# A change to a kernel

A Trainium2 kernel in Tile for eight cores. Each change is traced through the code before it is run; then its result is given, and at the end why.

## The inputs

From the reference program:

~~~python
kernel_name = 'mk_adaln_ffn_d1_seqx_r4_2a9412'
~~~

The reference program's inputs, by name, type and shape, before any split over the cores:

~~~text
x: bfloat16 [2, 1024, 256]
cond_512: bfloat16 [2, 128]
L0_cond_down_project: bfloat16 [256, 64]
L0_cond_down_gamma: bfloat16 [128, 64]
L0_cond_down_beta: bfloat16 [128, 64]
L0_cond_up_project: bfloat16 [64, 256]
L0_cond_up_gamma: bfloat16 [128, 256]
L0_cond_up_beta: bfloat16 [128, 256]
L0_ffn_w1: bfloat16 [1024, 256]
L0_ffn_b1: bfloat16 [1024]
L0_ffn_w2: bfloat16 [256, 1024]
L0_ffn_b2: bfloat16 [256]
~~~

## The kernel

This version passes the check below.

~~~python
from concourse import mybir
from concourse.libnrt import CoreAddress, get_dma_mask_from_physical, logical_to_physical_core_id
F32 = mybir.dt.float32
BF16 = mybir.dt.bfloat16
F16 = mybir.dt.float16
I16 = mybir.dt.int16
ALU = mybir.AluOpType
ACTF = mybir.ActivationFunctionType
AX = mybir.AxisListType
MAGIC = 1536.0
EPS = 1e-5
AFLOOR = 1e-5 * (1e-5 ** 0.5)
GROUPS = [[range(0, 3), range(3, 7), range(7, 8)], [range(0, 2), range(2, 5), range(5, 7), range(7, 8)]]
HALVES = (1, 2, 3, 4)
CORES = ("core_a", "core_b", "hbm")
def input_shard_spec():
    return {
        "x": ("core_a", ("core_b", "hbm"), None),
        "cond_512": ("core_a", None),
        "L0_ffn_w1": (CORES, None),
        "L0_ffn_w2": (None, CORES),
    }
def engines_to_rank0(base, rank):
    dst = logical_to_physical_core_id(base)
    src = logical_to_physical_core_id(base + rank)
    return CoreAddress.from_physical(dst), get_dma_mask_from_physical(src, dst)
def kernel(tc, ins, outs):
    nc = tc.nc
    out = outs[0]
    with (
        tc.sbuf_pool(name="const", bufs=1) as cp,
        tc.psum_pool(name="ptp", bufs=2) as ptp,
        tc.psum_pool(name="psm", bufs=2) as psm,
        tc.psum_pool(name="ph", bufs=4) as ph,
    ):
        def sb(shape, dt, name):
            return cp.tile(shape, dt, name=name)
        x_sb = sb([128, 2, 256], BF16, "x_sb")
        w1 = sb([128, 256], BF16, "w1")
        w2 = sb([128, 2, 128], BF16, "w2")
        cond = sb([128, 1], BF16, "cond")
        gd = sb([128, 2, 64], BF16, "gd")
        gu = sb([128, 2, 256], BF16, "gu")
        pd = sb([128, 2, 64], BF16, "pd")
        pu = sb([128, 256], BF16, "pu")
        b1 = sb([128, 1024], BF16, "b1")
        b2 = sb([128, 256], BF16, "b2")
        ident = sb([128, 128], BF16, "ident")
        ident16 = sb([128, 128], F16, "ident16")
        avg = sb([128, 128], F32, "avg")
        half = sb([128, 2], F32, "half")
        warm = sb([128, 256], BF16, "warm")
        tiny = sb([128, 2], F32, "tiny")
        condb = sb([128, 128], BF16, "condb")
        cond2 = sb([128, 192], BF16, "cond2")
        wd = sb([128, 2, 128], BF16, "wd")
        dbb = sb([128, 128], BF16, "dbb")
        wu = sb([128, 256], BF16, "wu")
        xT = sb([128, 2, 256], BF16, "xT")
        xs = sb([128, 256], BF16, "xs")
        act = sb([128, 256], BF16, "act")
        junk = sb([128, 256], BF16, "junk")
        part = sb([128, 2], F32, "part")
        parts = [sb([128, 8, 1], F32, f"parts{k}") for k in range(2)]
        mean = sb([128, 6], F32, "mean")
        wr = [sb([128, 256], BF16, f"wr{k}") for k in range(2)]
        wn = [sb([128, 256], BF16, f"wn{k}") for k in range(2)]
        wq = [sb([128, 256], BF16, f"wq{k}") for k in range(2)]
        w1T = sb([128, 8, 2, 128], BF16, "w1T")
        w2T = sb([128, 8, 256], BF16, "w2T")
        every = [[sb([128, len(ranks), 256], BF16, f"every{t}{ranks[0]}") for ranks in GROUPS[t]] for t in range(2)]
        st = [sb([128, 8], F32, f"st{t}") for t in range(2)]
        sg = [sb([128, 8], F32, f"sg{t}") for t in range(2)]
        q16 = [sb([128, 256], F16, f"q16{t}") for t in range(2)]
        qT = [sb([128, 256], BF16, f"qT{t}") for t in range(2)]
        dg = [sb([128, 128], BF16, f"dg{t}") for t in range(2)]
        g = [sb([128, 1026], F32, f"g{t}") for t in range(2)]
        jy = sb([128, 257], F32, "jy")
        jg = sb([128, 1025], F32, "jg")
        g16 = [sb([128, 1024], F16, f"g16{t}") for t in range(2)]
        gT = [sb([128, 1024], BF16, f"gT{t}") for t in range(2)]
        xb = [sb([128, 256], F32, f"xb{t}") for t in range(2)]
        outv = out[:, :, :].rearrange("b (r p t) d -> p (b r) t d", r=4, p=128, t=2)
        with (
            tc.collective(replica_groups=[list(range(8))], sems=11,
                          shared_outs=[parts[0][:], parts[1][:], w1T[:], w2T[:], *(e[:] for pair in every for e in pair)]) as cc,
            tc.manual_schedule(),
        ):
            nc.sync.dma_start(w1[:], ins["L0_ffn_w1"][:, :])
            nc.sync.dma_start(x_sb[:], ins["x"][0].rearrange("(p t) d -> p t d", t=2))
            nc.sync.dma_start(cond[:], ins["cond_512"].rearrange("o c -> c o"))
            nc.sync.dma_start(gd[:, 0, :], ins["L0_cond_down_gamma"][:, :])
            nc.sync.dma_start(pd[:], ins["L0_cond_down_project"].rearrange("(t p) h -> p t h", p=128))
            nc.sync.dma_start(gd[:, 1, :], ins["L0_cond_down_beta"][:, :])
            nc.sync.dma_start(gu[:, 0, :], ins["L0_cond_up_gamma"][:, :])
            nc.sync.dma_start(w2[:], ins["L0_ffn_w2"].rearrange("(t p) f -> p t f", p=128))
            nc.sync.dma_start(b1[:], ins["L0_ffn_b1"][:].unsqueeze(0).to_broadcast([128, 1024]))
            nc.vector.memset(tiny[:], 0.0)
            nc.vector.memset(ident[:], 1.0)
            nc.gpsimd.affine_select(
                out=ident[:], in_=ident[:], compare_op=ALU.is_equal, fill=0.0, base=0,
                pattern=[[-1, 128]], channel_multiplier=1,
            )
            nc.gpsimd.dma_start(gu[:, 1, :], ins["L0_cond_up_beta"][:, :])
            nc.gpsimd.dma_start(pu[0:64, :], ins["L0_cond_up_project"][:, :])
            nc.scalar.activation(tiny[:, 0:1], tiny[:, 1:2], ACTF.Gelu)
            nc.vector.memset(warm[:], 0.0)
            nc.vector.memset(cond2[:], 0.0)
            nc.vector.memset(pu[64:128, :], 1.0)
            nc.vector.memset(avg[:], 0.5 / 262144.0)
            nc.vector.memset(half[:, 0:1], 0.5)
            nc.vector.memset(half[:, 1:2], -0.5)
            for t in range(2):
                nc.vector.memset(g[t][:, 0:1], 32.0 * EPS ** 0.5)
                nc.vector.memset(g[t][:, 1025:1026], AFLOOR)
            pg_g, pg_b, pu_gb, pys = (ph.tile([128, 512], F32, tag="h", name=f"e{i}") for i in range(4))
            py = [psm.tile([128, 512], F32, tag="sm", name=f"py{t}") for t in range(2)]
            for t in range(2):
                nc.vector.memset(py[t][:, 0:1], 16.0 * EPS ** 0.5)
                nc.vector.memset(py[t][:, 257:258], AFLOOR)
            nc.vector.memset(pys[:, 0:1], 16.0 * EPS ** 0.5)
            fill = pg_b
            def filler(n, w=256):
                for _ in range(n):
                    nc.tensor.matmul(fill[:, 256:256 + w], warm[:, 0:128], warm[:, 0:w], start=True, stop=True)
            def sums_out(k):
                inc = cc.remote_dma_broadcast_einops(parts[k][:], part[:, k:k + 1], remote_sem=cc.sems[k], repeat="R p f -> S p R f")
                cc.wait_inc(cc.sems[k], inc, acquire=[parts[k][:]])
            filler(7)
            nc.scalar.activation(junk[:], w1[:], ACTF.Abs, accum_out=part[:, 0:1])
            sums_out(0)
            nc.gpsimd.dma_start(b2[:], ins["L0_ffn_b2"][:].unsqueeze(0).to_broadcast([128, 256]))
            nc.vector.tensor_copy(ident16[:], ident[:])
            ptw = ptp.tile([128, 1024], BF16, tag="tp", name="ptw")
            for c in range(2):
                nc.tensor.transpose(ptw[:, c * 128:(c + 1) * 128], w1[:, c * 128:(c + 1) * 128], ident[:])
            nc.scalar.copy(wr[0][:], ptw[:, 0:256])
            filler(1)
            ptx = ptp.tile([128, 1024], BF16, tag="tp", name="ptx")
            for t in range(2):
                for c in range(2):
                    nc.tensor.transpose(ptx[:, c * 256 + t * 128:c * 256 + t * 128 + 128],
                                        x_sb[:, t, c * 128:(c + 1) * 128], ident[:])
            nc.vector.tensor_copy(condb[:], cond[:].to_broadcast([128, 128]))
            nc.vector.tensor_reduce(mean[:, 0:1], parts[0][:].rearrange("p r o -> p (r o)"), AX.X, ALU.add)
            nc.scalar.copy(cond2[:, 64:128], cond[:].to_broadcast([128, 64]))
            nc.vector.tensor_copy(xT[:].rearrange("p c t -> p (c t)"), ptx[:, 0:512])
            nc.gpsimd.tensor_add(xs[:], xT[:, 0, :], xT[:, 1, :])
            nc.tensor.matmul(py[0][:, 1:257], ident[:], x_sb[:, 0, :], start=True, stop=False)
            nc.tensor.matmul(pg_g[:, 0:64], condb[:], gd[:, 0, :], start=True, stop=True)
            filler(1)
            for c in range(2):
                nc.vector.tensor_mul(wd[:, c, :].rearrange("p (k h) -> p k h", k=2), pd[:, c, :].unsqueeze(1).to_broadcast([128, 2, 64]),
                                     pg_g[:, 0:64].unsqueeze(1).to_broadcast([128, 2, 64]))
            pms = [None, None]
            def sums_in(k):
                pms[k] = ptp.tile([128, 512], F32, tag="tp", name="pm")
                if k:
                    nc.tensor.matmul(pms[k][:, 0:8], avg[:], parts[k][:].rearrange("p r o -> p (r o)"), start=True, stop=True)
                else:
                    nc.tensor.matmul(pms[k][:, 0:1], avg[:], mean[:, 0:1], start=True, stop=True)
            def thresh_sum(k):
                nc.vector.tensor_reduce(mean[:, k:k + 1], pms[k][:, 0:8], AX.X, ALU.add)
            def thresh(k):
                nc.vector.tensor_scalar(mean[:, 2 + k:3 + k], mean[:, 1:2] if k else pms[k][:, 0:1], 0.5 * EPS, None, op0=ALU.max)
            def ternary_a(k):
                nc.vector.tensor_scalar(wn[k][:], wr[k][:], -1.0, mean[:, 2 + k:3 + k], op0=ALU.mult, op1=ALU.is_gt)
            def ternary_b(k):
                nc.vector.scalar_tensor_tensor(wq[k][:], wr[k][:], mean[:, 2 + k:3 + k], wn[k][:], op0=ALU.is_gt, op1=ALU.subtract)
            sums_in(0)
            nc.tensor.matmul(pg_b[:, 0:64], condb[:], gd[:, 1, :], start=True, stop=True)
            nc.scalar.copy(dbb[:].rearrange("p (k h) -> p k h", k=2), pg_b[:, 0:64].unsqueeze(1).to_broadcast([128, 2, 64]))
            pdn = ptp.tile([128, 512], F32, tag="tp", name="pdn")[:, 0:256]
            nc.tensor.matmul(pdn, wd[:, 0, :], xT[:, 0, :], start=True, stop=False)
            nc.tensor.matmul(pu_gb[:, 0:256], cond2[:, 0:128], gu[:, 1, :], start=True, stop=False)
            nc.tensor.matmul(pu_gb[:, 0:256], cond2[:, 64:192], gu[:, 0, :], start=False, stop=True)
            nc.tensor.matmul(pdn, wd[:, 1, :], xT[:, 1, :], start=False, stop=False)
            nc.tensor.matmul(pdn, dbb[:], xs[:], start=False, stop=True)
            for t in range(2):
                nc.scalar.activation(act[:, t * 128:(t + 1) * 128], pdn[:, t * 128:(t + 1) * 128], ACTF.Relu)
            nc.tensor.matmul(pys[:, 1:257], ident[:], x_sb[:, 0, :], start=True, stop=False)
            nc.tensor.matmul(py[1][:, 1:257], ident[:], x_sb[:, 1, :], start=True, stop=False)
            thresh(0)
            ternary_a(0)
            ternary_b(0)
            nc.vector.tensor_mul(wu[:], pu[:], pu_gb[:, 0:256])
            nc.vector.reciprocal(mean[:, 4:5], mean[:, 2:3])
            nc.scalar.activation(junk[:], w2[:].rearrange("p t f -> p (t f)"), ACTF.Abs, accum_out=part[:, 1:2])
            inc = cc.remote_dma_broadcast_einops(w1T[:].rearrange("p r c f -> p r (c f)"), wq[0][:], remote_sem=cc.sems[2], repeat="R p f -> S p R f")
            cc.wait_inc(cc.sems[2], inc, acquire=[w1T[:]])
            sums_out(1)
            def y_mm(t, dst):
                nc.tensor.matmul(dst[:, 1:257], act[:, t * 128:(t + 1) * 128], wu[:], start=False, stop=True)
            def y_sq(t, src):
                nc.scalar.activation(jy[:], src[:, 0:257], ACTF.Square, scale=1.0 / 32.0, accum_out=st[t][:, 1:2])
            def y_quant(t):
                nc.vector.tensor_reduce(st[t][:, 0:1], py[t][:, 1:258], AX.X, ALU.max, apply_absolute_value=True)
                if t:
                    y_diag(0)
                nc.vector.tensor_scalar(st[t][:, 7:8], st[t][:, 0:1], 1.0 / 127.0, None, op0=ALU.mult)
                if t:
                    thresh_sum(1)
                nc.vector.reciprocal(st[t][:, 2:3], st[t][:, 7:8])
                if t:
                    thresh(1)
                if t:
                    nc.scalar.activation(q16[t][:], py[t][:, 1:257], ACTF.Copy, scale=st[t][:, 2:3], bias=MAGIC)
                else:
                    for s in (slice(0, 128), slice(128, 256)):
                        nc.vector.tensor_scalar(q16[t][:, s], py[t][:, 1 + s.start:1 + s.stop], st[t][:, 2:3], MAGIC, op0=ALU.mult, op1=ALU.add)
            def y_scale(t):
                nc.gpsimd.tensor_tensor(st[t][:, 4:5], st[t][:, 1:2], half[:, 0:1], ALU.pow)
                nc.gpsimd.tensor_scalar(st[t][:, 6:7], st[t][:, 2:3], st[t][:, 4:5], mean[:, 4:5], op0=ALU.mult, op1=ALU.mult)
            def y_trans(t):
                ptq = [ptp.tile([128, 1024], F16, tag="tp", name="ptq")]
                ptq.append(ptq[0] if t else ph.tile([128, 1024], F16, tag="h", name="ptqb"))
                for c in range(2):
                    nc.tensor.transpose(ptq[c][:, c * 128:(c + 1) * 128], q16[t][:, c * 128:(c + 1) * 128], ident16[:])
                if t == 0:
                    y_sq(1, py[1])
                    nc.scalar.copy(wr[1][:], ptw[:, 0:256])
                    for c in range(2):
                        s = slice(c * 128, (c + 1) * 128)
                        nc.scalar.activation(qT[t][:, s], ptq[c][:, s], ACTF.Copy, bias=-MAGIC)
                else:
                    nc.vector.tensor_scalar(qT[t][:], ptq[0][:, 0:256], MAGIC, None, op0=ALU.subtract)
            def y_diag(t):
                nc.vector.tensor_scalar(dg[t][:], ident[:], st[t][:, 6:7], None, op0=ALU.mult)
                nc.vector.reciprocal(st[t][:, 5:6], st[t][:, 6:7])
            y_mm(0, py[0])
            y_mm(0, pys)
            y_mm(1, py[1])
            ptw = ptp.tile([128, 1024], BF16, tag="tp", name="ptw")
            for c in range(2):
                nc.tensor.transpose(ptw[:, c * 128:(c + 1) * 128], w2[:, c, :], ident[:])
            y_sq(0, pys)
            y_quant(0)
            y_scale(0)
            filler(6)
            y_trans(0)
            sums_in(1)
            y_quant(1)
            ternary_a(1)
            ternary_b(1)
            y_scale(1)
            h = [[ph.tile([128, 512], F32, tag="h", name=f"h{t}{n}") for n in range(2)] for t in range(2)]
            def mm1(t, n, parts=(0, 1, 2)):
                s = h[t][n][:]
                for c in parts:
                    if c < 2:
                        nc.tensor.matmul(s, qT[t][:, c * 128:(c + 1) * 128], w1T[:, n * 4:(n + 1) * 4, c, :],
                                         start=(c == 0), stop=False)
                    else:
                        nc.tensor.matmul(s, dg[t][:], b1[:, n * 512:(n + 1) * 512], start=False, stop=True)
            mm1(0, 0)
            mm1(0, 1, (0,))
            y_trans(1)
            y_diag(1)
            mm1(0, 1, (1, 2))
            inc = cc.remote_dma_broadcast_einops(w2T[:], wq[1][:], remote_sem=cc.sems[3], repeat="R p f -> S p R f")
            cc.wait_inc(cc.sems[3], inc, acquire=[w2T[:]])
            for t in range(2):
                nc.gpsimd.tensor_tensor(xb[t][:], x_sb[:, t, :], b2[:], ALU.add)
            mm1(1, 0)
            mm1(1, 1)
            def gelu(t):
                for n in range(2):
                    nc.scalar.activation(g[t][:, 1 + n * 512:1 + (n + 1) * 512], h[t][n][:], ACTF.Gelu, scale=st[t][:, 5:6])
            def gmax(t, n):
                s = slice(1 + n * 512, n * 512 + 513 + n)
                nc.vector.tensor_reduce(sg[t][:, n:n + 1], g[t][:, s], AX.X, ALU.max, apply_absolute_value=True)
                if n == 1:
                    nc.vector.tensor_scalar(sg[t][:, 7:8], sg[t][:, 1:2], sg[t][:, 0:1], 1.0 / 127.0, op0=ALU.max, op1=ALU.mult)
                    nc.vector.reciprocal(sg[t][:, 2:3], sg[t][:, 7:8])
            def gsq(t, lo=0, hi=1025, col=3):
                nc.scalar.activation(jg[:, lo:hi], g[t][:, lo:hi], ACTF.Square, scale=1.0 / 64.0, accum_out=sg[t][:, col:col + 1])
            def grms(t):
                if t == 0:
                    nc.gpsimd.tensor_tensor(sg[t][:, 3:4], sg[t][:, 3:4], sg[t][:, 4:5], ALU.add)
                nc.gpsimd.tensor_tensor(sg[t][:, 5:6], sg[t][:, 3:4], half[:, 1:2], ALU.pow)
            def gscale(t):
                eng = nc.vector if t else nc.gpsimd
                eng.tensor_scalar(sg[t][:, 6:7], sg[t][:, 7:8], sg[t][:, 5:6], mean[:, 3:4], op0=ALU.mult, op1=ALU.mult)
            def gquant(t, n, eng, w=512):
                o, i = g16[t][:, n * w:(n + 1) * w], g[t][:, 1 + n * w:1 + (n + 1) * w]
                if eng is nc.scalar:
                    nc.scalar.activation(o, i, ACTF.Copy, scale=sg[t][:, 2:3], bias=MAGIC)
                else:
                    eng.tensor_scalar(o, i, sg[t][:, 2:3], MAGIC, op0=ALU.mult, op1=ALU.add)
            def gtrans(t, n, w=512):
                if w == 512:
                    pt = ptp.tile([128, 1024], F16, tag="tp", name="ptg")
                else:
                    pt = ph.tile([128, 1024], F16, tag="h", name="ptg")
                for c in range(0, w, 128):
                    nc.tensor.transpose(pt[:, c:c + 128], g16[t][:, n * w + c:n * w + c + 128], ident16[:])
                return pt
            def gevac(t, n, pt, eng, w=512):
                s = slice(n * w, (n + 1) * w)
                i = pt[:, n % 2 * w:(n % 2 + 1) * w] if t == 0 else pt[:, 0:w]
                if eng is nc.scalar:
                    nc.scalar.activation(gT[t][:, s], i, ACTF.Copy, bias=-MAGIC)
                else:
                    nc.vector.tensor_scalar(gT[t][:, s], i, MAGIC, None, op0=ALU.subtract)
            def mm2(t, pos, order):
                for i, (k, c) in enumerate(order):
                    cols, po = pos[k]
                    nc.tensor.matmul(po[:, cols], gT[t][:, c * 128:(c + 1) * 128], w2T[:, c, cols],
                                     start=all(q != k for q, _ in order[:i]), stop=all(q != k for q, _ in order[i + 1:]))
            def combine(t, pos):
                for cols, po in pos:
                    own = every[t][0][:, 0, cols]
                    nc.vector.scalar_tensor_tensor(own, po[:, cols], sg[t][:, 6:7], xb[t][:, cols], op0=ALU.mult, op1=ALU.add)
            def send(t, pos):
                engines = [mybir.EngineType.Pool] + ([mybir.EngineType.SP] if t else [])
                for arm in tc.SwitchCoreId(engines, n=128):
                    rank = arm.logical % 8
                    base = arm.logical - rank
                    pieces = [cols for cols, _ in pos] if rank in HALVES else [slice(0, 256)]
                    for k, ranks in enumerate(GROUPS[t]):
                        if rank and rank in ranks:
                            dst, mask = engines_to_rank0(base, rank)
                            for cols in pieces:
                                cc.remote_dma(every[t][k][:, ranks.index(rank), cols], every[t][0][:, 0, cols], remote_sem=cc.sems[4 + 3 * t + k],
                                              pid=dst.pnc, routing_id=dst.rid, dma_engine_mask=mask, local_sem=cc.sems[0])
                    if t and rank:
                        cc.wait_inc(cc.sems[0], (1 + len(pieces)) * mask.bit_count(), acquire_for_writing=[e[0][:, 0, :] for e in every], block_collective=True)
                    elif t:
                        for u in range(2):
                            for k, ranks in enumerate(GROUPS[u]):
                                total = sum((2 if u and j in HALVES else 1) * engines_to_rank0(base, j)[1].bit_count() for j in ranks if j)
                                cc.wait_inc(cc.sems[4 + 3 * u + k], total, acquire=[every[u][k][:]])
                                nc.sync.dma_start(outv[:, ranks.start:ranks[-1] + 1:ranks.step, u, :], every[u][k][:])
            gelu(0)
            gmax(0, 0)
            gmax(0, 1)
            gsq(0, 0, 513, 3)
            gelu(1)
            gsq(0, 513, 1025, 4)
            gquant(0, 0, nc.vector)
            gquant(0, 1, nc.gpsimd)
            nc.gpsimd.tensor_tensor(mean[:, 5:6], parts[0][:, 0, :], parts[1][:, 0, :], ALU.add)
            nc.gpsimd.tensor_tensor(junk[:, 0:1], w1T[:, 0, 0, 0:1], w2T[:, 0, 0:1], ALU.add)
            grms(0)
            gscale(0)
            t0a = gtrans(0, 0)
            t0b = gtrans(0, 1)
            gmax(1, 0)
            for n in range(4):
                gevac(0, n, (t0a, t0b)[n // 2], nc.scalar, 256)
            gmax(1, 1)
            po0 = [(slice(0, 256), psm.tile([128, 512], F32, tag="sm", name="po"))]
            mm2(0, po0, [(0, c) for c in range(8)])
            gsq(1)
            chunks = (0, 2, 1, 3)
            gquant(1, 0, nc.vector, 256)
            nc.vector.tensor_copy(sg[0][:, 1:2], sg[0][:, 6:7])
            gquant(1, 2, nc.gpsimd, 256)
            gquant(1, 1, nc.vector, 256)
            gquant(1, 3, nc.gpsimd, 256)
            combine(0, po0)
            t1 = {n: gtrans(1, n, 256) for n in chunks}
            grms(1)
            send(0, po0)
            for n, eng in zip(chunks, (nc.scalar, nc.scalar, nc.vector, nc.vector)):
                gevac(1, n, t1[n], eng, 256)
            gscale(1)
            po1 = [(slice(0, 128), psm.tile([128, 512], F32, tag="sm", name="po")),
                   (slice(128, 256), ph.tile([128, 512], F32, tag="h", name="po"))]
            mm2(1, po1, [(k, c) for k in range(2) for c in range(8)])
            combine(1, po1)
            send(1, po1)
~~~

## The check

Each version is built for the chip and then run in the instruction-level simulator with its race detector on. The run must end, and the outputs must be finite and agree with the reference within bounds. A version can fail by a data race, a semaphore race, a deadlock, NaN or inf, wrong values, a read of memory that it has not written, or a refusal by the build. The simulator fills memory that was never written with NaN and refuses most reads of bytes that still belong to an earlier tile. Tile gives a tile its slot at its first write; tiles of one tag take their slots in the order in which the code first writes them, while other ready work may be reordered; a deadlock over slots is found when the kernel is built.

## Change 1, to the kernel above

~~~diff
--- before.py
+++ after.py
@@ -82,7 +82,7 @@
         xb = [sb([128, 256], F32, f"xb{t}") for t in range(2)]
         outv = out[:, :, :].rearrange("b (r p t) d -> p (b r) t d", r=4, p=128, t=2)
         with (
-            tc.collective(replica_groups=[list(range(8))], sems=11,
+            tc.collective(replica_groups=[list(range(8))], sems=8,
                           shared_outs=[parts[0][:], parts[1][:], w1T[:], w2T[:], *(e[:] for pair in every for e in pair)]) as cc,
             tc.manual_schedule(),
         ):
@@ -123,6 +123,8 @@
             def filler(n, w=256):
                 for _ in range(n):
                     nc.tensor.matmul(fill[:, 256:256 + w], warm[:, 0:128], warm[:, 0:w], start=True, stop=True)
+            def group_sem(t, k):
+                return cc.sems[((0, 1, 4), (5, 6, 7, 4))[t][k]]
             def sums_out(k):
                 inc = cc.remote_dma_broadcast_einops(parts[k][:], part[:, k:k + 1], remote_sem=cc.sems[k], repeat="R p f -> S p R f")
                 cc.wait_inc(cc.sems[k], inc, acquire=[parts[k][:]])
@@ -321,7 +323,7 @@
                         if rank and rank in ranks:
                             dst, mask = engines_to_rank0(base, rank)
                             for cols in pieces:
-                                cc.remote_dma(every[t][k][:, ranks.index(rank), cols], every[t][0][:, 0, cols], remote_sem=cc.sems[4 + 3 * t + k],
+                                cc.remote_dma(every[t][k][:, ranks.index(rank), cols], every[t][0][:, 0, cols], remote_sem=group_sem(t, k),
                                               pid=dst.pnc, routing_id=dst.rid, dma_engine_mask=mask, local_sem=cc.sems[0])
                     if t and rank:
                         cc.wait_inc(cc.sems[0], (1 + len(pieces)) * mask.bit_count(), acquire_for_writing=[e[0][:, 0, :] for e in every], block_collective=True)
@@ -329,7 +331,7 @@
                         for u in range(2):
                             for k, ranks in enumerate(GROUPS[u]):
                                 total = sum((2 if u and j in HALVES else 1) * engines_to_rank0(base, j)[1].bit_count() for j in ranks if j)
-                                cc.wait_inc(cc.sems[4 + 3 * u + k], total, acquire=[every[u][k][:]])
+                                cc.wait_inc(group_sem(u, k), total, acquire=[every[u][k][:]])
                                 nc.sync.dma_start(outv[:, ranks.start:ranks[-1] + 1:ranks.step, u, :], every[u][k][:])
             gelu(0)
             gmax(0, 0)
~~~

### Trace

1. Hunks in order.
   - `sems=11` becomes `sems=8`, so legal indices are 0 to 7.
   - `group_sem(t, k)` is added: t=0 gives 0, 1, 4 and t=1 gives 5, 6, 7, 4.
   - In `send`, `remote_sem` was 4, 5, 6 for t=0 and 7 to 10 for t=1; it now comes from that table.
   - In rank 0's arm the `wait_inc` takes the same table.
   
   No buffer, bank, tag or shape changes.

2. Index range. GROUPS[0] has three groups and GROUPS[1] has four, so k runs 0..2 and 0..3. The tuples have lengths 3 and 4, and the largest entry is 7, inside `sems=8`. `cc` and `group_sem` are both defined before `send` is called. This closes.

3. All uses of each semaphore on rank 0:
   - 0: `sums_out(0)`, then group (0,0), fed by ranks 1 and 2.
   - 1: `sums_out(1)`, then group (0,1), fed by ranks 3 to 6.
   - 2: w1T. 3: w2T.
   - 4: group (0,2) from rank 7 and group (1,3) from rank 7.
   - 5, 6, 7: groups (1,0), (1,1), (1,2), one use each.
   
   On the other ranks semaphore 0 is also `local_sem`, as before.

4. Semaphore 0: can rank 1's piece raise rank 0's count before rank 0's wait for `parts[0]` is met? Rank 1 sends after `combine(0, po0)`, which reads `mm2`, which reads w1T-fed activations and w2T. Those need rank 0's share of the broadcast of `wq[0]`. Rank 0 writes `wq[0]` in `ternary_b(0)`, after `thresh(0)`, `sums_in(0)` and the reduce over `parts[0]`, which is behind the wait. So on rank 0 the sums count was complete before rank 1 could send. The later Pool read of `parts[0]` sees a level already reached. The value argument closes.

5. Semaphore 1: the same question for rank 3. Its send needs w2T, hence rank 0's `wq[1]`, hence `thresh(1)` and `thresh_sum(1)`, the latter of which reads `pms[1]`, made from `parts[1]` behind its wait. All eight increments of semaphore 1 had arrived by then. The group wait afterwards counts ranks 3, 4, 5, 6 once each for u=0; rank 3 and 4 pieces both use the t=0 count of one. That holds too.

6. Totals. For u=0 each rank sends one piece, since `po0` has one entry. For u=1 ranks in HALVES send two and `total` doubles them; rank 7 is outside HALVES and sends one. With m = `mask.bit_count()` for rank 7, semaphore 4 receives m from t=0 and m from t=1, and the two waits ask for m each. The sums agree, so nothing hangs on a short count.

7. Semaphore 4: can the wait for group (0,2) be met by increments of group (1,3)? Rank 7 issues `every[0][2]` in `send(0, po0)` and `every[1][3]` in `send(1, po1)`. Its only wait on `cc.sems[0]` is `if t and rank`, after the second issue. Between the two stands local work: `gevac`, `mm2`, `combine`. None of it waits for the first piece to land or for rank 0 to consume it. Both DMAs may therefore be in flight together.

8. Numbers, with m = 2 for illustration: t=0 posts +1 on engine A and is late on engine B; t=1 posts +1 on engine A. Semaphore 4 reads 2, rank 0's first wait passes, and `nc.sync.dma_start(outv[...])` reads `every[0][2]` while B's bytes are missing. The Trainium skill's DMA page describes this case: engines finish independently, and two in-flight DMAs on one semaphore let the later fill the earlier's count. With m = 1 the strongly ordered increment on one engine would protect the data; the mask's value is not printed.

9. Could the order of waits hide it? Rank 0 waits u=0 k=0, 1, 2 first, then u=1; nothing from rank 0 goes back to rank 7. The first wait stays at the intermediate level m of a counter fed by two transfers. By contrast semaphores 0 in `local_sem`, and the HALVES pieces, are each waited for once, at the full sum.

10. Weighing. Reuse of 0 and 1 is ordered through the w1T and w2T exchanges. Sharing 4 leaves a wait that t=1 increments can help to meet, on any schedule as far as ordering goes, whether or not the timing shows stale bytes. The forecast is a semaphore race at rank 0's wait for group (0,2); the residual doubt is a single-engine mask.

Verdict before the run: it fails with a semaphore race (chance of passing: 12 in 100).

### Result

The version failed with a semaphore race.

~~~text
concourse.bass_interp.WorkerRaceCondition: Worker process crashed during simulation: 1 (exit code 1)
Worker 1 raised bass_rust.SemaphoreRace: SP (I-3229) waits for semaphore $105 collective_4_88 >= 8, which can be met by core 7 (I-401) (incremented it to 8) and also by core 7 (I-540) (incremented it to 16): on hardware the wait may pass after either.
~~~

## Trying a fix

Steps 7 and 8 found it: rank 0's SP wait for `every[0][2]` asks 8 on `collective_4_88`, likely `cc.sems[4]`, and core 7's I-401 and I-540 are its two pieces. The repair waits once, at the full 16, for both buffers, keeping eight semaphores.

~~~diff
--- before.py
+++ after.py
@@ -332,6 +332,14 @@
                             for k, ranks in enumerate(GROUPS[u]):
                                 total = sum((2 if u and j in HALVES else 1) * engines_to_rank0(base, j)[1].bit_count() for j in ranks if j)
-                                cc.wait_inc(group_sem(u, k), total, acquire=[every[u][k][:]])
-                                nc.sync.dma_start(outv[:, ranks.start:ranks[-1] + 1:ranks.step, u, :], every[u][k][:])
+                                done = [(u, k)]
+                                if (u, k) == (0, 2):
+                                    held = total
+                                    continue
+                                if (u, k) == (1, 3):
+                                    total += held
+                                    done = [(0, 2), (1, 3)]
+                                cc.wait_inc(group_sem(u, k), total, acquire=[every[a][b][:] for a, b in done])
+                                for a, b in done:
+                                    nc.sync.dma_start(outv[:, ranks.start:ranks[-1] + 1:ranks.step, a, :], every[a][b][:])
             gelu(0)
             gmax(0, 0)
~~~

Both stores now wait for 8 + 8 = 16, which only both pieces together supply, so no intermediate level is waited for. Both groups cover `range(7, 8)`, so the output slices stay right. The remaining risk is semaphore 0: rank 0's arm and the other arms announce different totals on it, and the join's padding could meet the wait for group (0,0). Semaphores 0 and 1 are otherwise ordered through the weight broadcasts. Chance of passing: 80 in 100.

The patched version passed the check.

The pass bears out the cause: one wait at the sum of both pieces, with eight semaphores and the shared slot kept. The patched version was not run on a chip. The patch cures the fault, but gives up an overlap: the store of `every[0][2]` now also waits for `every[1][3]`. The feared padding on semaphore 0 did not show. Another place is `group_sem`, with `(1, 3)` on slot 2 once w1T's wait is ordered before `sums_out(1)`; not run.

## Why change 1 failed

The rule is the checker's: a remote increment that a wait did not count is reported when it is ordered neither after that wait nor after the increments that the wait counted, because the wait may then pass on either increment. In rank 0's arm `cc.wait_inc` only declares the count; the SP store to `outv` that reads the acquired buffer is what waits for it. Before the change, `4 + 3 * t + k` gave rank 7's two groups slots 6 and 10, so neither piece could help the other's count.

On a chip no printed line or message shows wrong bytes.

The trace in hindsight. The forecast was right. Step 7 decided it, and step 8 carried it to the wait for `(0,2)`. Step 9 already pointed to the repair: pieces that share a slot are safe when they are waited for once, at the full sum.

Step 5 is false in "All eight increments": a push adds 2 per sender, so eight senders give 16, or 32 for a Shared destination. Its ordering argument does not depend on that. Step 7's "Its only wait on `cc.sems[0]`" is also false as written: `sums_out(0)` declares a wait on that semaphore on every rank. That count is reached before the first send, so it orders nothing between the two pieces and the conclusion of step 7 holds.

Step 8 took m = 2 for illustration, and step 10 kept a single-engine mask as a doubt; the result settles m as 8. The reuse of slots 0 and 1 by `(0,0)` and `(0,1)`, cleared in steps 4 and 5, also stands in the patched version, which passed.

To carry over. When semaphores are merged to save slots, list for each slot every sender and every awaited count, and look for a transfer outside an awaited count whose increment is ordered neither after that wait nor after the increments that the wait counts.
